# A change to a kernel

A Trainium2 kernel in Tile for eight cores. Each change is traced through the code before it is run; then its result is given, and at the end why.

## The inputs

From the reference program:

~~~python
kernel_name = 'mk_seq_preln_d1_jaxref_r8_8495e8'
~~~

The reference program's inputs, by name, type and shape, before any split over the cores:

~~~text
L0_attn_x: bfloat16 [4, 1024, 256]
L0_attn_z: bfloat16 [4, 256, 256]
L0_attn_W_bc: bfloat16 [128, 256]
L0_attn_W_dt: bfloat16 [256, 64]
L0_attn_b_dt: bfloat16 [256]
L0_attn_A_log: bfloat16 [256, 32]
L0_attn_D_param: bfloat16 [256]
L0_ffn_conv_w: bfloat16 [256, 2]
L0_ffn_Wq: bfloat16 [256, 128]
L0_ffn_Wk: bfloat16 [256, 128]
L0_ffn_Wv: bfloat16 [256, 256]
L0_ffn_Wg: bfloat16 [256, 256]
L0_ffn_router_w: bfloat16 [16, 16, 2]
L0_ffn_Wout: bfloat16 [256, 256]
~~~

## The kernel

This version passes the check below.

~~~python
import math
from contextlib import ExitStack
import concourse.bass as bass
from concourse import mybir
from concourse.libnrt import (
    PhysicalAddress,
    get_dma_mask_from_physical,
    logical_to_physical_core_id,
)
F32 = mybir.dt.float32
BF = mybir.dt.bfloat16
HF = mybir.dt.float16
OP = mybir.AluOpType
ACT = mybir.ActivationFunctionType
AX = mybir.AxisListType
ENG = mybir.EngineType
GROUPS = [list(range(8))]
EPS = 1e-5
NG = 32
def input_shard_spec():
    return {
        "L0_attn_x": (("core_a", "core_b"), None, None),
        "L0_attn_W_dt": ("hbm", None),
        "L0_attn_b_dt": ("hbm",),
        "L0_attn_A_log": ("hbm", None),
        "L0_attn_D_param": ("hbm",),
    }
def kernel(tc, ins, outs):
    nc = tc.nc
    V, S, G, T = nc.vector, nc.scalar, nc.gpsimd, nc.tensor
    out = outs[0]
    x = ins["L0_attn_x"]
    with ExitStack() as st:
        P = st.enter_context(tc.tile_pool(name="cst", bufs=1))
        PS = st.enter_context(tc.tile_pool(name="ps", bufs=1, space=bass.MemoryType.PSUM))
        early = st.enter_context(ExitStack())
        F = early.enter_context(tc.tile_pool(name="front", bufs=1))
        L = early.enter_context(tc.tile_pool(name="loop", bufs=3))
        psf = st.enter_context(ExitStack())
        PF = psf.enter_context(tc.tile_pool(name="psf", bufs=1, space=bass.MemoryType.PSUM))
        st.enter_context(tc.manual_schedule(engines={ENG.PE, ENG.Activation, ENG.DVE, ENG.Pool, ENG.SP}))
        def bank(i, name, dt=F32):
            return (PS if i < 4 else PF).tile([128, 512 if dt == F32 else 1024], dt, name=name, tag=f"b{i}")
        yrecv = P.tile([128, 8, 128], F32, name="yrecv")
        PIECES = ((0, 1), (1, 2), (2, 3), (3, 4))
        evs = [P.tile([128, 8, 256 * (b - a)], BF, name=f"ev{a}") for a, b in PIECES]
        S.preload_act_table_set("natural_log_exp_and_others")
        xb = P.tile([128, 8, 256], BF, name="xb")
        xr = x[0].rearrange("(c p) d -> p c d", p=128)
        wbc = F.tile([128, 256], BF, name="wbc")
        wdt = F.tile([128, 64], BF, name="wdt")
        alog = F.tile([128, 32], BF, name="alog")
        bdr = F.tile([128, 2, 128], BF, name="bdr")
        nc.sync.dma_start(out=wbc[:], in_=ins["L0_attn_W_bc"][:, :])
        nc.scalar.dma_start(out=wdt[:], in_=ins["L0_attn_W_dt"][:, :])
        for j in range(4):
            (nc.sync if j % 2 == 0 else nc.scalar).dma_start(
                out=xb[:, 2 * j : 2 * j + 2], in_=xr[:, 2 * j : 2 * j + 2]
            )
        nc.scalar.dma_start(
            out=bdr[:, 0], in_=ins["L0_attn_b_dt"][:].unsqueeze(0).broadcast_to([128, 128])
        )
        nc.sync.dma_start(
            out=alog[:], in_=ins["L0_attn_A_log"][:, :]
        )
        nc.sync.dma_start(
            out=bdr[:, 1], in_=ins["L0_attn_D_param"][:].unsqueeze(0).broadcast_to([128, 128])
        )
        idb = F.tile([128, 128], BF, name="idb")
        idf = P.tile([128, 128], F32, name="idf")
        zer = F.tile([128, 512], HF, name="zer")
        G.memset(zer[:], 0.0)
        for t in (idb, idf):
            G.memset(t[:], 0.0)
            G.affine_select(
                out=t[:], in_=t[:], compare_op=OP.not_equal, fill=1.0, base=0,
                pattern=[[-1, 128]], channel_multiplier=1,
            )
        eps = P.tile([128, 1], F32, name="eps")
        G.memset(eps[:], EPS)
        off = (V.partition_id() % 2) * 128
        off_g = (G.partition_id() % 2) * 128
        idh = P.tile([128, 128], HF, name="idh")
        V.tensor_copy(out=idh[:], in_=idb[:])
        ktr = [F.tile([128, 1024], HF, name=f"kt{i}") for i in range(4)]
        for t in ktr:
            G.memset(t[:, 0:1], 0.0)
        dD = F.tile([128, 128], BF, name="dD")
        dsel = F.tile([8, 8, 128], F32, name="dsel")
        wsum = F.tile([128, 1], F32, name="wsum")
        V.tensor_reduce(out=wsum[:], in_=wbc[:], axis=AX.X, op=OP.add)
        V.tensor_scalar(out=wsum[:], in0=wsum[:], scalar1=1.0 / 256, scalar2=None, op0=OP.mult)
        wcf = F.tile([128, 256], F32, name="wcf")
        V.tensor_scalar(out=wcf[:], in0=wbc[:], scalar1=wsum[:], scalar2=None, op0=OP.subtract)
        warm = bank(7, "warm")
        def spin(n):
            for _ in range(n):
                T.matmul(warm[:], zer[:, 0:128], zer[:], start=True, stop=True)
        spin(5)
        pw = bank(6, "pw", BF)
        pc = bank(4, "pc")
        pt = bank(5, "pt")
        T.transpose(pw[0:64, 0:128], wdt[:], idb[:])
        spin(1)
        wdtT = F.tile([64, 128], F32, name="wdtT")
        V.tensor_copy(out=wdtT[:], in_=pw[0:64, 0:128])
        for k in range(2):
            T.transpose(pt[:, 128 * k : 128 * k + 128], wcf[:, 128 * k : 128 * k + 128], idf[:])
        for k in range(2):
            T.matmul(
                pc[:, 128 * k : 128 * k + 128], wcf[0:64, 128 * k : 128 * k + 128], wdtT[:],
                start=True, stop=True,
            )
        wall = F.tile([128, 2, 2, 192], HF, name="wall")
        ptv = pt[:, 0:256].rearrange("p (k n) -> p k n", k=2)[:, :, 64:128]
        pcv = pc[:, 0:256].rearrange("p (k n) -> p k n", k=2)
        wf = F.tile([128, 2, 192], F32, name="wf")
        S.copy(out=wf[:, :, 128:192], in_=ptv)
        S.copy(out=wf[:, :, 0:128], in_=pcv)
        G.tensor_copy(out=wall[:, 0], in_=wf[:])
        G.tensor_tensor(out=wall[:, 1], in0=wf[:], in1=wall[:, 0], op=OP.subtract)
        st6 = F.tile([128, 8, 6], F32, name="st6")
        mv = F.tile([128, 8, 2], F32, name="mv")
        v8 = F.tile([128, 8], F32, name="v8")
        lv = F.tile([128, 8], F32, name="lv")
        rstd = P.tile([128, 8], F32, name="rstd")
        r2 = F.tile([128, 8], F32, name="r2")
        std = F.tile([128, 8], F32, name="std")
        nmean = F.tile([128, 8], F32, name="nmean")
        def stats(cs):
            for c in cs:
                V.bn_stats(out=st6[:, c], in_=xb[:, c])
                if c:
                    V.bn_aggr(out=mv[:, c - 1], in_=st6[:, c - 1])
        stats((0, 1, 2, 3, 4))
        stats((5, 6, 7))
        V.bn_aggr(out=mv[:, 7], in_=st6[:, 7])
        V.tensor_scalar(out=v8[:], in0=mv[:, :, 1], scalar1=EPS, scalar2=None, op0=OP.add)
        V.tensor_scalar(out=nmean[:], in0=mv[:, :, 0], scalar1=-1.0, scalar2=None, op0=OP.mult)
        xT = F.tile([128, 2, 1024], BF, name="xT")
        for j in range(4):
            pk = PS.tile([128, 2, 512], BF, name=f"pk{j}", tag=f"b{j}")
            for c in (2 * j, 2 * j + 1):
                for k in range(2):
                    T.transpose(
                        pk[:, k, 128 * (c % 2) : 128 * (c % 2) + 128], xb[:, c, 128 * k : 128 * k + 128], idb[:]
                    )
            if j == 3:
                V.tensor_copy(out=xT[:, :, 256 * j : 256 * j + 256], in_=pk[:, :, 0:256])
            else:
                S.copy(out=xT[:, :, 256 * j : 256 * j + 256], in_=pk[:, :, 0:256])
            if j == 1:
                aneg = P.tile([128, 32], F32, name="aneg")
                S.activation(aneg[:], alog[:], ACT.Exp)
                G.tensor_scalar(out=aneg[:], in0=aneg[:], scalar1=-1.0, scalar2=None, op0=OP.mult)
        S.activation(lv[:], v8[:], ACT.Ln)
        S.activation(rstd[:], lv[:], ACT.Exp, scale=-0.5)
        S.activation(r2[:], lv[:], ACT.Exp, scale=-1.0)
        S.preload_act_table(ACT.Softplus)
        pd = [bank((4, 5, 6, 7)[i], f"pd{i}") for i in range(4)]
        def pdv(c):
            return pd[c // 2][:, 128 * (c % 2) : 128 * (c % 2) + 128]
        def by_position(o, c, lo, hi):
            n = 0
            for a in range(2):
                for k in range(2):
                    T.matmul(
                        o, xT[:, k, 128 * c : 128 * c + 128], wall[:, a, k, lo:hi],
                        start=(n == 0), stop=(n == 3), skip_group_check=True,
                    )
                    n += 1
        for c in range(8):
            by_position(pdv(c), c, 0, 128)
        bct = F.tile([128, 8, 64], F32, name="bct")
        pbc = bank(0, "pbc")
        for c in range(8):
            by_position(pbc[:, 64 * c : 64 * c + 64], c, 128, 192)
        dtT = F.tile([128, 1024], F32, name="dtT")
        zd = F.tile([128, 8, 128], F32, name="zd")
        d32 = F.tile([128, 8, 128], F32, name="d32")
        xcr = F.tile([128, 8, 128], F32, name="xcr")
        duh = F.tile([128, 8, 128], HF, name="duh")
        nmT = F.tile([8, 128], F32, name="nmT")
        cl1 = F.tile([128, 8], HF, name="cl1")
        clr = F.tile([1, 1024], HF, name="clr")
        clb = F.tile([128, 1024], HF, name="clb")
        dBs, dCs = {}, {}
        def diag(ds, g, col, name):
            ds[g] = L.tile([128, 8, 128], HF, name=name)
            G.affine_select(
                out=ds[g][:], in_=bct[:, :, col : col + 1].broadcast_to([128, 8, 128]), compare_op=OP.is_equal,
                fill=0.0, base=0, pattern=[[0, 8], [-1, 128]], channel_multiplier=1,
            )
        def diag_b(g):
            diag(dBs, g, g, "dB")
        def diag_c(g):
            diag(dCs, g, 32 + g, "dC")
        def centre(eng, off, c):
            eng.tensor_scalar(
                out=xcr[:, c], in0=xb[:, c, bass.ds(off, 128)], scalar1=nmean[:, c : c + 1],
                scalar2=r2[:, c : c + 1], op0=OP.add, op1=OP.mult,
            )
        ptd = [bank(2 + h, f"ptd{h}") for h in range(2)]
        for h in range(2):
            for c in range(4 * h, 4 * h + 4):
                V.scalar_tensor_tensor(
                    out=zd[:, c], in0=pdv(c), scalar=rstd[:, c : c + 1], in1=bdr[:, 0],
                    op0=OP.mult, op1=OP.add,
                )
            S.activation(d32[:, 4 * h : 4 * h + 4], zd[:, 4 * h : 4 * h + 4], ACT.Softplus)
            for c in range(4):
                T.transpose(ptd[h][:, 128 * c : 128 * c + 128], d32[:, 4 * h + c], idf[:])
        S.preload_act_table(ACT.Exp)
        for c in range(6):
            centre(G, off_g, c)
        pbv = pbc[:].rearrange("p (c n) -> p c n", c=8)
        def delta_u(h):
            cs = slice(4 * h, 4 * h + 4)
            V.tensor_tensor(out=duh[:, cs], in0=d32[:, cs], in1=xcr[:, cs], op=OP.mult)
        delta_u(0)
        V.tensor_copy(out=bct[:, :, 0:32], in_=pbv[:, :, 0:32])
        dBs[0] = L.tile([128, 8, 128], HF, name="dB")
        for h in range(2):
            G.affine_select(
                out=dBs[0][:, 4 * h : 4 * h + 4], in_=bct[:, 4 * h : 4 * h + 4, 0:1].broadcast_to([128, 4, 128]),
                compare_op=OP.is_equal, fill=0.0, base=0, pattern=[[0, 4], [-1, 128]], channel_multiplier=1,
            )
        for c in range(6, 8):
            centre(V, off, c)
        delta_u(1)
        V.tensor_copy(out=bct[:, :, 32:64], in_=pbv[:, :, 32:64])
        diag_b(1)
        pnm = bank(1, "pnm")
        T.transpose(pnm[0:8, 0:128], nmean[:], idf[:])
        psf.close()
        psw = st.enter_context(ExitStack())
        PW = psw.enter_context(
            tc.tile_pool(name="psw", bufs=2, space=bass.MemoryType.PSUM, reuse_waits="tile")
        )
        ats, wps, kTs = {}, {}, {}
        def decay(g):
            ats[g] = L.tile([128, 1024], HF, name="at")
            S.activation(ats[g][:], dtT[:], ACT.Exp, scale=aneg[:, g : g + 1])
        def inject(g):
            wps[g] = PW.tile([128, 1024], F32, name="wp", tag="wp")
            for c in range(8):
                T.matmul(
                    wps[g][:, 128 * c : 128 * c + 128], duh[:, c], dBs[g][:, c], start=True, stop=True,
                    skip_group_check=True,
                )
        def scan(g):
            V.tensor_tensor_scan(
                out=ktr[g % 4][:, 1:1024], data0=wps[g][:, 0:1023], data1=ats[g][:, 1:1024], initial=0.0,
                op0=OP.add, op1=OP.mult,
            )
        def scan_half(g, h):
            cut = 512 if g == 0 else 640
            k, a, b = ktr[g % 4], cut * h, 1024 if h else cut
            V.tensor_tensor_scan(
                out=k[:, max(a, 1) : b], data0=wps[g][:, max(a, 1) - 1 : b - 1], data1=ats[g][:, max(a, 1) : b],
                initial=k[:, a - 1 : a] if h else 0.0, op0=OP.add, op1=OP.mult,
            )
        def turn(g):
            if g < NG - 2:
                pk = bank(2, f"kT{g}", HF)
            else:
                pk = PW.tile([128, 2048], HF, name="kTl", tag="wp")
            k = ktr[g % 4]
            for c in range(8):
                T.transpose(pk[:, 128 * c : 128 * c + 128], k[:, 128 * c : 128 * c + 128], idh[:])
            kTs[g] = L.tile([128, 8, 128], HF, name="kTs")
            S.copy(out=kTs[g][:].rearrange("p c d -> p (c d)"), in_=pk[:, 0:1024])
        def sums_turned(g):
            for c in range(8):
                T.matmul(
                    ypv(c), dCs[g][:, c], kTs[g][:, c],
                    start=False, stop=False, skip_group_check=True,
                )
        inject(0)
        for g in range(2):
            ats[g] = L.tile([128, 1024], HF, name="at")
            for h in range(2):
                S.activation(ats[g][:, 512 * h : 512 * h + 512], ptd[h][:], ACT.Exp, scale=aneg[:, g : g + 1])
        for h in range(2):
            S.copy(out=dtT[:, 512 * h : 512 * h + 512], in_=ptd[h][:])
        S.copy(out=nmT[:], in_=pnm[0:8, 0:128])
        for h in range(2):
            scan_half(0, h)
        off_s = (S.partition_id() % 2) * 128
        inject(1)
        yp = []
        def ypv(c):
            r, i = (0, c) if c < 4 else (c // 2 - 1, c % 2)
            return yp[r][:, 128 * i : 128 * i + 128]
        due = F.tile([128, 8, 128], F32, name="due")
        xst = F.tile([128, 4, 128], F32, name="xst")
        gbc = F.tile([128, 8, 32], F32, name="gbc")
        gt_ = F.tile([128, 8], F32, name="gt_")
        half = T.partition_id() % 2
        MEANS = (7, 8, 9, 10, 11, 13, 15, 17)
        def own(step):
            if step == 0:
                G.affine_select(
                    out=dD[:], in_=bdr[:, 1], compare_op=OP.is_equal, fill=0.0, base=0, pattern=[[-1, 128]],
                    channel_multiplier=1,
                )
            elif step == 4:
                G.affine_select(
                    out=dsel[:], in_=bdr[0:8, 1].unsqueeze(1).broadcast_to([8, 8, 128]), compare_op=OP.is_equal, fill=0.0,
                    base=0, pattern=[[-1, 8], [0, 128]], channel_multiplier=1,
                )
            elif step == 2:
                G.tensor_tensor(out=gbc[:], in0=bct[:, :, 0:32], in1=bct[:, :, 32:64], op=OP.mult)
                G.tensor_tensor(out=std[:], in0=v8[:], in1=rstd[:], op=OP.mult)
            elif step == 5:
                V.tensor_reduce(out=gt_[:], in_=gbc[:], axis=AX.X, op=OP.add)
            elif step in (8, 12, 16, 20):
                cs = slice(step // 2 - 4, step // 2 - 2)
                G.tensor_tensor(out=due[:, cs], in0=d32[:, cs], in1=xcr[:, cs], op=OP.mult)
            if 3 <= step < 7:
                c = step - 3
                S.mul(out=xst[:, c], in_=xb[:, c, bass.ds(off_s, 128)], mul=std[:, c : c + 1])
                for a in (2 * c, 2 * c + 1):
                    T.matmul(
                        ypv(a), xT[:, bass.ds(half, 1), 128 * a : 128 * a + 128].rearrange("p o t -> p (o t)"), dD[:],
                        start=False, stop=False, skip_group_check=True,
                    )
            if step in MEANS:
                c = MEANS.index(step)
                T.matmul(ypv(c), nmT[:], dsel[:, c], start=False, stop=False, skip_group_check=True)
            if step in (19, 21, 23, 25):
                c = (step - 19) // 2
                T.matmul(ypv(c), idf[:], xst[:, c], start=False, stop=False, skip_group_check=True)
            if 10 <= step < 26 and step % 2 == 0:
                c = step // 2 - 5
                S.mul(out=due[:, c], in_=due[:, c], mul=gt_[:, c : c + 1])
            if 12 <= step < 28 and step % 2 == 0:
                c = step // 2 - 6
                T.matmul(ypv(c), idf[:], due[:, c], start=False, stop=False, skip_group_check=True)
        wk = P.tile([128, 2, 128], BF, name="wk")
        wv = P.tile([128, 2, 256], BF, name="wv")
        wq = P.tile([128, 2, 128], BF, name="wq")
        wg = P.tile([128, 2, 256], BF, name="wg")
        wo = P.tile([128, 2, 256], BF, name="wo")
        rw = P.tile([128, 256, 2], BF, name="rw")
        cwb = P.tile([128, 2, 2], BF, name="cwb")
        cwf = P.tile([128, 2, 2], F32, name="cwf")
        wgp = P.tile([128, 2, 16, 16], BF, name="wgp")
        wkr = P.tile([128, 4, 2, 128], HF, name="wkr")
        wkl = P.tile([128, 4, 2, 128], HF, name="wkl")
        rc = P.tile([128, 3, 64, 4], F32, name="rc")
        rs = P.tile([128, 3, 64, 4], F32, name="rs")
        xr_ = P.tile([128, 3, 32, 2, 4], F32, name="xr_")
        mask = P.tile([128, 4, 4, 16], F32, name="mask")
        def wload(t, key):
            nc.sync.dma_start(out=t[:], in_=ins[key][:, :].rearrange("(k p) n -> p k n", p=128))
        def load_ffn_a():
            wload(wk, "L0_ffn_Wk")
            wload(wv, "L0_ffn_Wv")
            nc.sync.dma_start(
                out=rw[:].rearrange("p d r -> p (d r)"),
                in_=ins["L0_ffn_router_w"][:, :, :].flatten().unsqueeze(0).broadcast_to([128, 512]),
            )
            nc.sync.dma_start(out=cwb[:], in_=ins["L0_ffn_conv_w"][:, :].rearrange("(k p) r -> p k r", p=128))
        def load_ffn_b():
            wload(wq, "L0_ffn_Wq")
            wload(wg, "L0_ffn_Wg")
            wop = ins["L0_ffn_Wout"][:, :].rearrange("(h e) n -> e h n", e=16)
            for k in range(2):
                nc.sync.dma_start(out=wo[:, k], in_=wop[8 * k : 8 * k + 8])
        def prep_steps():
            S.copy(out=cwf[:], in_=cwb[:])
            yield
            S.copy(out=wkr[:, 0], in_=wk[:])
            yield
            for k in range(2):
                S.copy(out=wgp[:, k], in_=wg[:, k].rearrange("p (h e) -> p e h", e=16))
                yield
            wk3 = wk[:].rearrange("p k (h i) -> p (k h) i", i=4)
            for dl in range(3):
                yield dl
                for i in range(4):
                    ang = (dl + 1) / 10000.0 ** (i / 4.0)
                    S.mul(out=rc[:, dl, :, i], in_=wk3[:, :, i], mul=math.cos(ang))
                    yield
                    S.mul(out=rs[:, dl, :, i], in_=wk3[:, :, i], mul=math.sin(ang))
                    yield
        rd = P.tile([128, 256], F32, name="rd")
        wvr = P.tile([128, 2, 256], F32, name="wvr")
        def rotate(dl):
            c4 = rc[:, dl].rearrange("p (h r) i -> p h r i", r=2)
            s4 = rs[:, dl].rearrange("p (h r) i -> p h r i", r=2)
            G.tensor_tensor(out=xr_[:, dl, :, 0], in0=c4[:, :, 0], in1=s4[:, :, 1], op=OP.add)
            G.tensor_tensor(out=xr_[:, dl, :, 1], in0=c4[:, :, 1], in1=s4[:, :, 0], op=OP.subtract)
        def rotated(dl):
            return xr_[:, dl].rearrange("p h r i -> p (h r i)")
        def rotate_hi(dl):
            S.copy(out=wkr[:, dl + 1].rearrange("p k n -> p (k n)"), in_=rotated(dl))
        def rotate_lo(dl):
            G.tensor_tensor(
                out=wkl[:, dl + 1].rearrange("p k n -> p (k n)"), in0=rotated(dl),
                in1=wkr[:, dl + 1].rearrange("p k n -> p (k n)"), op=OP.subtract,
            )
        prep = prep_steps()
        for g in range(NG):
            if 0 < g < NG - 1:
                scan(g)
            if g:
                turn(g - 1)
            if g + 2 < NG:
                decay(g + 2)
            if g + 2 < NG:
                diag_b(g + 2)
            if g < NG - 1:
                diag_c(g)
            if 2 <= g + 1 < NG:
                inject(g + 1)
            if g == 5:
                G.tensor_copy(out=cl1[:], in_=bct[:, :, 63])
                for c in range(8):
                    nc.sync.dma_start(out=clr[:, 128 * c : 128 * c + 128], in_=cl1[:, c : c + 1])
                nc.sync.dma_start(out=clb[:], in_=clr[:].unsqueeze(1).broadcast_to([1, 128, 1024]))
            if g == 1:
                yp.extend(bank(r, f"yp{r}") for r in (0, 1, 3))
                for t in yp:
                    T.matmul(t[:], zer[:, 0:128], zer[:], start=True, stop=False, skip_group_check=True)
            own(g)
            if g >= 2:
                sums_turned(g - 2)
            if g == NG - 1:
                sums_turned(g - 1)
            if g == 2:
                load_ffn_a()
            if g == 4:
                load_ffn_b()
            if g == 11:
                cc = st.enter_context(
                    tc.collective(replica_groups=GROUPS, shared_outs=[yrecv[:]] + [e[:] for e in evs], sems=5)
                )
            if 8 <= g < 30 and next(prep) == 2:
                raise AssertionError
        G.tensor_tensor(out=rd[:], in0=rw[:, :, 0], in1=rw[:, :, 1], op=OP.subtract)
        G.tensor_tensor(out=wvr[:], in0=wv[:], in1=rd[:].unsqueeze(1).broadcast_to([128, 2, 256]), op=OP.mult)
        last = NG - 1
        z = L.tile([128, 1024], HF, name="z")
        def read_last(eng, a, b):
            eng.tensor_tensor(out=z[:, a:b], in0=ktr[last % 4][:, a:b], in1=clb[:, a:b], op=OP.mult)
        scan_half(last, 0)
        read_last(G, 0, 384)
        read_last(V, 384, 640)
        scan_half(last, 1)
        read_last(V, 640, 1024)
        for dl in range(2):
            rotate(dl)
        ysend = P.tile([128, 8, 128], F32, name="ysend")
        for c in range(8):
            T.matmul(
                ypv(c), z[:, 128 * c : 128 * c + 128], idh[:], start=False, stop=True, skip_group_check=True
            )
        for c in range(8):
            if c >= 4:
                V.scalar_tensor_tensor(
                    out=ysend[:, c], in0=ypv(c), scalar=rstd[:, c : c + 1], in1=xb[:, c, bass.ds(off, 128)],
                    op0=OP.mult, op1=OP.add,
                )
            else:
                S.mul(out=ysend[:, c], in_=ypv(c), mul=rstd[:, c : c + 1])
        for _ in prep:
            pass
        S.preload_act_table_set("natural_log_exp_and_others")
        for dl in range(2):
            rotate_hi(dl)
        inc = cc.remote_dma_broadcast_einops(
            yrecv[:], ysend[:], remote_sem=cc.sems[0], rearrange="R P S F -> S P R F"
        )
        cc.wait_inc(cc.sems[0], inc, acquire=[yrecv[:]])
        x1 = yrecv[:].rearrange("p (l f) d -> p l (f d)", l=4)
        early.close()
        psw.close()
        PF = st.enter_context(tc.tile_pool(name="psz", bufs=1, space=bass.MemoryType.PSUM, reuse_waits="tile"))
        Q = st.enter_context(tc.tile_pool(name="tail", bufs=1, reuse_waits="tile"))
        kb = [bank(4 + l, f"kb{l}") for l in range(4)]
        def spin2(n, o=None):
            for _ in range(n):
                T.matmul((o or kb[3])[:], idh[:], wv[:].rearrange("p k n -> p (k n)"), start=True, stop=True)
        spin2(20)
        rotate(2)
        rotate_hi(2)
        for dl in range(3):
            rotate_lo(dl)
        wdf = Q.tile([128, 2, 16], F32, name="wdf")
        wvm = Q.tile([128, 32], F32, name="wvm")
        wv3 = wv[:].rearrange("p k (h e) -> p (k h) e", e=16)
        V.tensor_reduce(out=wvm[:], in_=wv3, axis=AX.X, op=OP.add)
        V.tensor_reduce(
            out=wdf[:].rearrange("p k h -> p (k h)"),
            in_=wvr[:].rearrange("p k (h e) -> p (k h) e", e=16), axis=AX.X, op=OP.add,
        )
        V.tensor_scalar(out=wvm[:], in0=wvm[:], scalar1=1.0 / 16, scalar2=None, op0=OP.mult)
        wd = Q.tile([128, 2, 16], HF, name="wd")
        V.tensor_copy(out=wd[:], in_=wdf[:])
        wvc = Q.tile([128, 2, 16, 16], HF, name="wvc")
        for k in range(2):
            V.tensor_tensor(
                out=wvc[:, k].rearrange("p e h -> p h e"), in0=wv3[:, 16 * k : 16 * k + 16],
                in1=wvm[:, 16 * k : 16 * k + 16].unsqueeze(2).broadcast_to([128, 16, 16]), op=OP.subtract,
            )
        s26 = Q.tile([128, 4, 6], F32, name="s26")
        mv2 = Q.tile([128, 4, 2], F32, name="mv2")
        rs2 = Q.tile([128, 4], F32, name="rs2")
        lv2 = Q.tile([128, 4], F32, name="lv2")
        xn = Q.tile([128, 4, 256], F32, name="xn")
        for h in range(2):
            sl = slice(2 * h, 2 * h + 2)
            for l in (2 * h, 2 * h + 1):
                V.bn_stats(out=s26[:, l], in_=x1[:, l])
            for l in (2 * h, 2 * h + 1):
                V.bn_aggr(out=mv2[:, l], in_=s26[:, l])
            S.activation(lv2[:, sl], mv2[:, sl, 1], ACT.Ln, bias=eps[:])
            S.activation(rs2[:, sl], lv2[:, sl], ACT.Exp, scale=-0.5)
        for l in range(4):
            V.tensor_scalar(
                out=xn[:, l], in0=x1[:, l], scalar1=mv2[:, l, 0:1], scalar2=rs2[:, l : l + 1],
                op0=OP.subtract, op1=OP.mult,
            )
        S.preload_act_table(ACT.Silu)
        G.memset(mask[:], 0.0)
        for l in range(4):
            G.memset(mask[:, l, 0 : l + 1], 1.0)
        m0 = Q.tile([128, 2, 384], F32, name="m0")
        xcv = Q.tile([128, 2, 512], F32, name="xcv")
        xs = Q.tile([128, 2, 512], F32, name="xs")
        xsT = Q.tile([128, 2, 2, 512], HF, name="xsT")
        px = [bank(k, f"px{k}")[:, 0:384] for k in range(2)]
        px3 = bank(2, "px3")
        for l in range(4):
            for k in range(2):
                o_ = px[k][:, 128 * l : 128 * l + 128] if l < 3 else px3[:, 128 * k : 128 * k + 128]
                T.transpose(o_, xn[:, l, 128 * k : 128 * k + 128], idf[:])
        spin2(9)
        for k in (1, 0):
            for o_, i_, tap in ((m0[:, k], px[k], 0), (xcv[:, k, 0:128], px[k][:, 0:128], 1)):
                if k:
                    V.tensor_scalar(out=o_, in0=i_, scalar1=cwf[:, k, tap : tap + 1], scalar2=None, op0=OP.mult)
                else:
                    S.mul(out=o_, in_=i_, mul=cwf[:, k, tap : tap + 1])
        for k in (1, 0):
            for a, b, i_ in ((128, 384, px[k][:, 128:384]), (384, 512, px3[:, 128 * k : 128 * k + 128])):
                V.scalar_tensor_tensor(
                    out=xcv[:, k, a:b], in0=i_, scalar=cwf[:, k, 1:2], in1=m0[:, k, a - 128 : b - 128],
                    op0=OP.mult, op1=OP.add,
                )
        for k in (1, 0):
            S.activation(xsT[:, 0, k], xcv[:, k], ACT.Silu)
        for k in (1, 0):
            S.activation(xs[:, k], xcv[:, k], ACT.Silu)
        def proj(o, l, *terms, first=True, last=True):
            n, end = 0, 2 * len(terms) - 1
            for a, w_ in terms:
                for k in range(2):
                    T.matmul(
                        o, xsT[:, a, k, 128 * l : 128 * l + 128], w_(k), start=(first and n == 0),
                        stop=(last and n == end), skip_group_check=True,
                    )
                    n += 1
        def keys(l, m, part):
            dl = l - m
            hi = lambda k: wkr[:, dl, k]
            terms = [[(0, hi)], [(1, hi)]]
            if dl:
                terms[0].append((0, lambda k: wkl[:, dl, k]))
            proj(kb[l][:, 128 * m : 128 * m + 128], m, *terms[part], first=part == 0 and m == 0, last=part == 1)
        pdl = bank(3, "pdl")[:, 0:64]
        pq = bank(2, "pq")
        pv = [bank(i, f"pv{i}") for i in range(2)]
        for l in range(4):
            proj(pdl[:, 16 * l : 16 * l + 16], l, (0, lambda k: wd[:, k]))
        rt = Q.tile([128, 4, 16], F32, name="rt")
        for k in (1, 0):
            V.tensor_tensor(out=xsT[:, 1, k], in0=xs[:, k], in1=xsT[:, 0, k], op=OP.subtract)
        V.tensor_scalar(out=rt[:].rearrange("p l h -> p (l h)"), in0=pdl, scalar1=0.0, scalar2=None, op0=OP.is_ge)
        def values(i):
            for l in (2 * i, 2 * i + 1):
                proj(
                    pv[i][:, 256 * (l % 2) : 256 * (l % 2) + 256], l,
                    (0, lambda k: wvc[:, k].rearrange("p e h -> p (e h)")),
                )
        for part in range(2):
            for l in range(4):
                proj(
                    pq[:, 128 * l : 128 * l + 128], l, (part, lambda k: wq[:, k]), first=part == l == 0,
                    last=part == 1,
                )
            for l in range(2):
                for m in range(l + 1):
                    keys(l, m, part)
            values(part)
        pg = [bank(2 + i, f"pg{i}") for i in range(2)]
        for l in (2, None, 3):
            if l is None:
                for g in range(4):
                    proj(
                        pg[g // 2][:, 256 * (g % 2) : 256 * (g % 2) + 256], g,
                        (0, lambda k: wgp[:, k].rearrange("p e h -> p (e h)")),
                    )
            else:
                for m in range(l + 1):
                    for part in range(2):
                        keys(l, m, part)
        q = Q.tile([128, 4, 128], F32, name="q")
        th = Q.tile([128, 64], F32, name="th")
        vv = Q.tile([128, 4, 256], HF, name="vv")
        sg = Q.tile([128, 4, 256], HF, name="sg")
        eq = Q.tile([128, 4, 4, 16], F32, name="eq")
        cnt = Q.tile([128, 4, 16], F32, name="cnt")
        inv = Q.tile([128, 4, 16], F32, name="inv")
        ws = Q.tile([128, 4, 16], F32, name="ws")
        ew = Q.tile([128, 4, 4, 16], F32, name="ew")
        S.activation(th[:], pdl, ACT.Abs)
        S.activation(th[:], th[:], ACT.Tanh, scale=0.5)
        V.tensor_tensor(
            out=eq[:], in0=rt[:].unsqueeze(1).broadcast_to([128, 4, 4, 16]),
            in1=rt[:].unsqueeze(2).broadcast_to([128, 4, 4, 16]), op=OP.is_equal,
        )
        G.tensor_tensor(out=eq[:], in0=eq[:], in1=mask[:], op=OP.mult)
        G.tensor_tensor(out=cnt[:], in0=eq[:, :, 0], in1=eq[:, :, 1], op=OP.add)
        G.tensor_tensor(out=inv[:], in0=eq[:, :, 2], in1=eq[:, :, 3], op=OP.add)
        G.tensor_tensor(out=cnt[:], in0=cnt[:], in1=inv[:], op=OP.add)
        S.activation(q[:].rearrange("p l d -> p (l d)"), pq[:], ACT.Silu)
        for i in range(2):
            S.copy(out=vv[:, 2 * i : 2 * i + 2].rearrange("p l d -> p (l d)"), in_=pv[i][:])
        for i in range(2):
            S.activation(sg[:, 2 * i : 2 * i + 2].rearrange("p l d -> p (l d)"), pg[i][:], ACT.Silu)
        S.preload_act_table_set("natural_log_exp_and_others")
        prod = Q.tile([128, 4, 4, 128], F32, name="prod")
        qk = Q.tile([128, 4, 4, 16], F32, name="qk")
        wgt = Q.tile([128, 4, 4, 16], HF, name="wgt")
        wvt = Q.tile([128, 10, 16, 16], HF, name="wvt")
        sq = Q.tile([128, 4, 256], BF, name="sq")
        rso = Q.tile([128, 4, 16], HF, name="rso")
        grs = Q.tile([128, 4, 16, 16], HF, name="grs")
        gt = Q.tile([128, 4, 256], HF, name="gt")
        gT = Q.tile([128, 4, 2, 128], HF, name="gT")
        fin = Q.tile([128, 1024], BF, name="fin")
        po, var = {}, {}
        def prod_(l):
            n = l + 1
            V.tensor_tensor(
                out=prod[:, l, 0:n], in0=kb[l][:, 0 : 128 * n].rearrange("p (m d) -> p m d", d=128),
                in1=q[:, l : l + 1].broadcast_to([128, n, 128]), op=OP.mult,
            )
        def red(l):
            n = l + 1
            V.tensor_reduce(
                out=qk[:, l, 0:n].rearrange("p m h -> p (m h)"),
                in_=prod[:, l, 0:n].rearrange("p m (h e) -> p (m h) e", e=8), axis=AX.X, op=OP.add,
            )
        def wgt_(l):
            n = l + 1
            V.scalar_tensor_tensor(
                out=wgt[:, l, 0:n], in0=qk[:, l, 0:n], scalar=0.5 * 8.0 ** -0.5, in1=ew[:, l, 0:n],
                op0=OP.mult, op1=OP.mult,
            )
        def wvt_(l):
            n, b0 = l + 1, l * (l + 1) // 2
            V.tensor_tensor(
                out=wvt[:, b0 : b0 + n],
                in0=vv[:, 0:n].rearrange("p m (e h) -> p m e h", h=16),
                in1=wgt[:, l, 0:n].unsqueeze(2).broadcast_to([128, n, 16, 16]), op=OP.mult,
            )
        def mm(l):
            n, b0 = l + 1, l * (l + 1) // 2
            pb = bank((0, 1, 4, 5)[l], f"po{l}")
            po[l], var[l] = pb[:, 0:256], pb[:, 256:272]
            for m in range(n):
                T.matmul(
                    po[l], idh[:], wvt[:, b0 + m].rearrange("p e h -> p (e h)"), start=(m == 0), stop=(m == l),
                    skip_group_check=True,
                )
        def square(l):
            S.activation(sq[:, l], po[l], ACT.Square, scale=0.25)
        idn = Q.tile([128, 128], BF, name="idn")
        G.tensor_copy(out=idn[:], in_=idh[:])
        warm2 = bank(3, "warm2")
        def variance(l):
            for e in range(16):
                T.matmul(
                    var[l], idn[:], sq[:, l, 16 * e : 16 * e + 16], start=(e == 0), stop=(e == 15),
                    skip_group_check=True,
                )
        lv3 = Q.tile([128, 4, 16], F32, name="lv3")
        def norm(l):
            S.activation(lv3[:, l], var[l], ACT.Ln, bias=eps[:])
            S.activation(rso[:, l], lv3[:, l], ACT.Exp, scale=-0.5)
        def grs_(l):
            V.tensor_tensor(
                out=grs[:, l], in0=sg[:, l].rearrange("p (e h) -> p e h", h=16),
                in1=rso[:, l].unsqueeze(1).broadcast_to([128, 16, 16]), op=OP.mult,
            )
        def gt_l(l):
            V.tensor_tensor(
                out=gt[:, l], in0=po[l], in1=grs[:, l].rearrange("p e h -> p (e h)"), op=OP.mult,
            )
        def send(i):
            a, b = PIECES[i]
            for arm in tc.SwitchCoreId([ENG.Pool, ENG.SP]):
                me = arm.logical % 8
                cores = [logical_to_physical_core_id(arm.logical - me + r, arm.node_id_4) for r in range(8)]
                to = PhysicalAddress.from_phys(cores[0], node_id=arm.node_id_4)
                masks = [get_dma_mask_from_physical(c, cores[0]) for c in cores]
                if me:
                    cc.remote_dma(
                        evs[i][:, me], fin[:, 256 * a : 256 * b], remote_sem=cc.sems[1 + i], pid=to.pnc,
                        routing_id=to.rid, dma_engine_mask=masks[me],
                    )
                else:
                    for l in range(a, b):
                        nc.sync.dma_start(out=out[l, 0:128], in_=fin[:, 256 * l : 256 * l + 256])
                    cc.wait_inc(
                        cc.sems[1 + i], sum(m.bit_count() for m in masks[1:]), acquire=[evs[i][:]]
                    )
                    for l in range(a, b):
                        nc.sync.dma_start(
                            out=out[l, 128:1024].rearrange("(c p) d -> p c d", p=128),
                            in_=evs[i][:, 1:8, 256 * (l - a) : 256 * (l - a) + 256],
                        )
        def flip(l0, n, b1):
            pgt = bank(b1, f"pgt{l0}", HF)
            for l in range(l0, l0 + n):
                for k in range(2):
                    c0 = 256 * (l - l0) + 128 * k
                    T.transpose(pgt[:, c0 : c0 + 128], gt[:, l, 128 * k : 128 * k + 128], idh[:])
            S.copy(out=gT[:, l0 : l0 + n].rearrange("p l k t -> p (l k t)"), in_=pgt[:, 0 : 256 * n])
        def project(l0, n, b2):
            pf = bank(b2, f"pf{l0}")
            for l in range(l0, l0 + n):
                for k in range(2):
                    T.matmul(
                        pf[:, 256 * (l - l0) : 256 * (l - l0) + 256], gT[:, l, k], wo[:, k], start=(k == 0),
                        stop=(k == 1), skip_group_check=True,
                    )
            return pf
        def add(l0, n, pf):
            V.tensor_tensor(
                out=fin[:, 256 * l0 : 256 * (l0 + n)], in0=pf[:, 0 : 256 * n],
                in1=x1[:, l0 : l0 + n].rearrange("p l d -> p (l d)"), op=OP.add,
            )
        prod_(0)
        prod_(1)
        red(0)
        red(1)
        V.reciprocal(out=inv[:], in_=cnt[:])
        prod_(2)
        V.scalar_tensor_tensor(
            out=ws[:], in0=th[:].rearrange("p (l h) -> p l h", l=4), scalar=1.0, in1=inv[:], op0=OP.add, op1=OP.mult
        )
        for a in (0, 2):
            G.tensor_tensor(
                out=ew[:, a : a + 2], in0=eq[:, a : a + 2],
                in1=ws[:, a : a + 2].unsqueeze(2).broadcast_to([128, 2, 4, 16]), op=OP.mult,
            )
        red(2)
        wgt_(0)
        wgt_(1)
        wvt_(0)
        mm(0)
        wvt_(1)
        mm(1)
        square(0)
        square(1)
        variance(0)
        variance(1)
        wgt_(2)
        prod_(3)
        wvt_(2)
        mm(2)
        spin2(2, warm2)
        red(3)
        norm(0)
        norm(1)
        square(2)
        grs_(0)
        wgt_(3)
        gt_l(0)
        flip(0, 1, 6)
        variance(2)
        wvt_(3)
        mm(3)
        norm(2)
        pf0 = project(0, 1, 7)
        square(3)
        grs_(1)
        gt_l(1)
        flip(1, 1, 3)
        add(0, 1, pf0)
        send(0)
        variance(3)
        norm(3)
        grs_(2)
        gt_l(2)
        pf1 = project(1, 1, 0)
        flip(2, 1, 6)
        add(1, 1, pf1)
        send(1)
        grs_(3)
        pf2 = project(2, 1, 1)
        gt_l(3)
        flip(3, 1, 3)
        pf3 = project(3, 1, 7)
        add(2, 1, pf2)
        send(2)
        add(3, 1, pf3)
        send(3)
~~~

## The check

Each version is built for the chip and then run in the instruction-level simulator with its race detector on. The run must end, and the outputs must be finite and agree with the reference within bounds. A version can fail by a data race, a semaphore race, a deadlock, NaN or inf, wrong values, a read of memory that it has not written, or a refusal by the build. The simulator fills memory that was never written with NaN and refuses most reads of bytes that still belong to an earlier tile. Tile gives a tile its slot at its first write; tiles of one tag take their slots in the order in which the code first writes them, while other ready work may be reordered; a deadlock over slots is found when the kernel is built.

## Change 1, to the kernel above

~~~diff
--- before.py
+++ after.py
@@ -351,7 +351,7 @@
         rc = P.tile([128, 3, 64, 4], F32, name="rc")
         rs = P.tile([128, 3, 64, 4], F32, name="rs")
         xr_ = P.tile([128, 3, 32, 2, 4], F32, name="xr_")
-        mask = P.tile([128, 4, 4, 16], F32, name="mask")
+        mask = P.tile([128, 4, 4, 16], HF, name="mask")
         def wload(t, key):
             nc.sync.dma_start(out=t[:], in_=ins[key][:, :].rearrange("(k p) n -> p k n", p=128))
         def load_ffn_a():
@@ -575,7 +575,7 @@
         pv = [bank(i, f"pv{i}") for i in range(2)]
         for l in range(4):
             proj(pdl[:, 16 * l : 16 * l + 16], l, (0, lambda k: wd[:, k]))
-        rt = Q.tile([128, 4, 16], F32, name="rt")
+        rt = Q.tile([128, 4, 16], HF, name="rt")
         for k in (1, 0):
             V.tensor_tensor(out=xsT[:, 1, k], in0=xs[:, k], in1=xsT[:, 0, k], op=OP.subtract)
         V.tensor_scalar(out=rt[:].rearrange("p l h -> p (l h)"), in0=pdl, scalar1=0.0, scalar2=None, op0=OP.is_ge)
@@ -594,15 +594,17 @@
             for l in range(2):
                 for m in range(l + 1):
                     keys(l, m, part)
-            values(part)
+            if part == 0:
+                values(0)
         pg = [bank(2 + i, f"pg{i}") for i in range(2)]
-        for l in (2, None, 3):
+        for l in (None, 2, 3):
             if l is None:
                 for g in range(4):
                     proj(
                         pg[g // 2][:, 256 * (g % 2) : 256 * (g % 2) + 256], g,
                         (0, lambda k: wgp[:, k].rearrange("p e h -> p (e h)")),
                     )
+                values(1)
             else:
                 for m in range(l + 1):
                     for part in range(2):
@@ -611,7 +613,7 @@
         th = Q.tile([128, 64], F32, name="th")
         vv = Q.tile([128, 4, 256], HF, name="vv")
         sg = Q.tile([128, 4, 256], HF, name="sg")
-        eq = Q.tile([128, 4, 4, 16], F32, name="eq")
+        eq = Q.tile([128, 4, 4, 16], HF, name="eq")
         cnt = Q.tile([128, 4, 16], F32, name="cnt")
         inv = Q.tile([128, 4, 16], F32, name="inv")
         ws = Q.tile([128, 4, 16], F32, name="ws")
@@ -622,16 +624,18 @@
             out=eq[:], in0=rt[:].unsqueeze(1).broadcast_to([128, 4, 4, 16]),
             in1=rt[:].unsqueeze(2).broadcast_to([128, 4, 4, 16]), op=OP.is_equal,
         )
-        G.tensor_tensor(out=eq[:], in0=eq[:], in1=mask[:], op=OP.mult)
-        G.tensor_tensor(out=cnt[:], in0=eq[:, :, 0], in1=eq[:, :, 1], op=OP.add)
-        G.tensor_tensor(out=inv[:], in0=eq[:, :, 2], in1=eq[:, :, 3], op=OP.add)
-        G.tensor_tensor(out=cnt[:], in0=cnt[:], in1=inv[:], op=OP.add)
+        V.tensor_tensor(out=eq[:], in0=eq[:], in1=mask[:], op=OP.mult)
+        V.tensor_reduce(out=cnt[:], in_=eq[:].rearrange("p l m h -> p l h m"), axis=AX.X, op=OP.add)
+        V.reciprocal(out=inv[:], in_=cnt[:])
+        V.scalar_tensor_tensor(
+            out=ws[:], in0=th[:].rearrange("p (l h) -> p l h", l=4), scalar=1.0, in1=inv[:], op0=OP.add, op1=OP.mult
+        )
+        for a in (0, 2):
+            G.tensor_tensor(
+                out=ew[:, a : a + 2], in0=eq[:, a : a + 2],
+                in1=ws[:, a : a + 2].unsqueeze(2).broadcast_to([128, 2, 4, 16]), op=OP.mult,
+            )
         S.activation(q[:].rearrange("p l d -> p (l d)"), pq[:], ACT.Silu)
-        for i in range(2):
-            S.copy(out=vv[:, 2 * i : 2 * i + 2].rearrange("p l d -> p (l d)"), in_=pv[i][:])
-        for i in range(2):
-            S.activation(sg[:, 2 * i : 2 * i + 2].rearrange("p l d -> p (l d)"), pg[i][:], ACT.Silu)
-        S.preload_act_table_set("natural_log_exp_and_others")
         prod = Q.tile([128, 4, 4, 128], F32, name="prod")
         qk = Q.tile([128, 4, 4, 16], F32, name="qk")
         wgt = Q.tile([128, 4, 4, 16], HF, name="wgt")
@@ -670,7 +674,7 @@
             )
         def mm(l):
             n, b0 = l + 1, l * (l + 1) // 2
-            pb = bank((0, 1, 4, 5)[l], f"po{l}")
+            pb = bank((4, 5, 0, 1)[l], f"po{l}")
             po[l], var[l] = pb[:, 0:256], pb[:, 256:272]
             for m in range(n):
                 T.matmul(
@@ -681,7 +685,6 @@
             S.activation(sq[:, l], po[l], ACT.Square, scale=0.25)
         idn = Q.tile([128, 128], BF, name="idn")
         G.tensor_copy(out=idn[:], in_=idh[:])
-        warm2 = bank(3, "warm2")
         def variance(l):
             for e in range(16):
                 T.matmul(
@@ -745,69 +748,68 @@
                 out=fin[:, 256 * l0 : 256 * (l0 + n)], in0=pf[:, 0 : 256 * n],
                 in1=x1[:, l0 : l0 + n].rearrange("p l d -> p (l d)"), op=OP.add,
             )
+        def vcopy(i):
+            S.copy(out=vv[:, 2 * i : 2 * i + 2].rearrange("p l d -> p (l d)"), in_=pv[i][:])
+        def gate(i):
+            S.activation(sg[:, 2 * i : 2 * i + 2].rearrange("p l d -> p (l d)"), pg[i][:], ACT.Silu)
+        vcopy(0)
         prod_(0)
-        prod_(1)
         red(0)
-        red(1)
-        V.reciprocal(out=inv[:], in_=cnt[:])
-        prod_(2)
-        V.scalar_tensor_tensor(
-            out=ws[:], in0=th[:].rearrange("p (l h) -> p l h", l=4), scalar=1.0, in1=inv[:], op0=OP.add, op1=OP.mult
-        )
-        for a in (0, 2):
-            G.tensor_tensor(
-                out=ew[:, a : a + 2], in0=eq[:, a : a + 2],
-                in1=ws[:, a : a + 2].unsqueeze(2).broadcast_to([128, 2, 4, 16]), op=OP.mult,
-            )
-        red(2)
         wgt_(0)
-        wgt_(1)
         wvt_(0)
         mm(0)
+        prod_(1)
+        red(1)
+        wgt_(1)
         wvt_(1)
+        gate(0)
+        gate(1)
+        S.preload_act_table_set("natural_log_exp_and_others")
+        square(0)
+        variance(0)
         mm(1)
-        square(0)
+        vcopy(1)
         square(1)
-        variance(0)
         variance(1)
+        norm(0)
+        norm(1)
+        prod_(2)
+        red(2)
         wgt_(2)
-        prod_(3)
+        grs_(0)
+        gt_l(0)
+        flip(0, 1, 2)
         wvt_(2)
         mm(2)
-        spin2(2, warm2)
+        square(2)
+        pf0 = project(0, 1, 3)
+        variance(2)
+        grs_(1)
+        gt_l(1)
+        add(0, 1, pf0)
+        send(0)
+        flip(1, 1, 6)
+        norm(2)
+        prod_(3)
+        pf1 = project(1, 1, 7)
         red(3)
-        norm(0)
-        norm(1)
-        square(2)
-        grs_(0)
         wgt_(3)
-        gt_l(0)
-        flip(0, 1, 6)
-        variance(2)
+        add(1, 1, pf1)
+        send(1)
         wvt_(3)
         mm(3)
-        norm(2)
-        pf0 = project(0, 1, 7)
         square(3)
-        grs_(1)
-        gt_l(1)
-        flip(1, 1, 3)
-        add(0, 1, pf0)
-        send(0)
+        grs_(2)
+        gt_l(2)
+        flip(2, 1, 2)
         variance(3)
         norm(3)
-        grs_(2)
-        gt_l(2)
-        pf1 = project(1, 1, 0)
-        flip(2, 1, 6)
-        add(1, 1, pf1)
-        send(1)
+        pf2 = project(2, 1, 3)
         grs_(3)
-        pf2 = project(2, 1, 1)
-        gt_l(3)
-        flip(3, 1, 3)
-        pf3 = project(3, 1, 7)
         add(2, 1, pf2)
         send(2)
+        gt_l(3)
+        flip(3, 1, 6)
+        pf3 = project(3, 1, 7)
         add(3, 1, pf3)
         send(3)
~~~

### Trace

1. Hunks in order.
 - `mask`, `rt` and `eq` go from F32 to HF, shapes unchanged.
 - `values(1)`, which writes `pv1` in bank 1, moves from the `part` loop to after the `pg` projections. These now precede `keys` for l=2 and l=3.
 - The masked product and the count leave Pool for Vector. The count becomes one `tensor_reduce`. `reciprocal`, `ws` and `ew` move up.
 - The block of copies into `vv`, Silus into `sg` and the table preload is removed. It returns as `vcopy`, `gate` and one preload.
 - `mm` takes banks (4, 5, 0, 1) instead of (0, 1, 4, 5).
 - `warm2` and its spin go.
 - The closing sequence is reordered, with flips on banks 2, 6, 2, 6 and projections on 3, 7, 3, 7.

2. Are the new dtypes legal and exact? `rt` and `eq` hold 0 or 1 and `mask` holds 0 or 1, all exact in fp16. `rt` is an SBUF output read from `pdl` in PSUM, so no narrow PSUM write arises. `ew` multiplies HF `eq` by F32 `ws` on Pool into F32. Neither operand is in PSUM, and the elementwise path computes in fp32. All operands start at partition 0, so the Trainium skill's VectorE warning about two SBUF inputs in different quadrants is not met.

3. Does the reduce count correctly? `eq[:].rearrange("p l m h -> p l h m")` has partition plus three free dims (4, 16, 4) and reduces m. The output `cnt` is [128, 4, 16] in F32, so no low-precision accumulator exists. For l=0 the mask leaves m=0, where `rt` is compared with itself, giving 1. For l=3 four terms are summed, the m=3 one always 1. `cnt` is at least 1 and the reciprocal is finite. `inv` was formerly scratch for the second half of the count; it is now written once, by `V.reciprocal`, before `ws` reads it.

4. Can Vector stall for ever on `ws` at its new place? It reads `th`, written by `S.activation(th[:], th[:], ACT.Tanh, scale=0.5)`. That follows Abs of `pdl`, which needs only `xsT[:, 0]` and `wd`. Scalar's queue before it holds the Silus of `xcv`. None needs a Vector instruction placed after `ws`. Pool then does `ew` and the `idn` copy; `wgt_(0)` and `variance(0)` come later. No cycle.

5. Does projecting `pg` earlier close a cycle on the PE? `pg0` takes bank 2 from `pq`, whose reader is the `q` Silu; `pg1` takes bank 3 from `pdl`, read by `rt` and Abs. Scalar reaches Abs, Tanh and the `q` Silu without needing `pg`, `values(1)` or later keys. `pq` is finished in the part=1 loop, whose `xsT[:, 1]` comes from Vector before `rt`. So the PE waits there and is released. `values(1)` then writes `pv1` over `px1`, whose readers ran before the Silus.

6. Are `vv` and `sg` written before use? `vcopy(0)` fills l=0,1. `wvt_(0)` reads `vv[:, 0:1]` and `wvt_(1)` reads `vv[:, 0:2]`. `vcopy(1)` precedes `wvt_(2)`, which reads `vv[:, 0:3]`. Both gates come before `grs_(0)`. The gates are Silu with only a copy between them and the `q` Silu; the single preload of `natural_log_exp_and_others` follows them and precedes every `norm`. The table order is sound.

7. Bank handovers, by tag:
 - b4: `kb0` to `po0`; `prod_(0)` precedes `mm(0)`.
 - b5: `kb1` to `po1`; `prod_(1)` precedes `mm(1)`.
 - b0: `pv0` to `po2`; `vcopy(0)` is the reader.
 - b1: `pv1` to `po3`; `vcopy(1)` is the reader.
 - b2: `pg0`, `pgt0`, `pgt2`; readers `gate(0)`, then the copy in `flip(0, 1, 2)`.
 - b3: `pg1`, `pf0`, `pf2`; readers `gate(1)`, then `add(0)`.
 - b6: `kb2`, `pgt1`, `pgt3`; readers `prod_(2)`, then flip 1's copy.
 - b7: `kb3`, `pf1`, `pf3`; readers `prod_(3)`, then `add(1)`.

 Each reader is issued in the code before the next owner's first write. A handover can still deadlock if that reader waits behind a later PE instruction, so the queues must be run.

8. First trips. PE: `mm(0)`, `variance(0)`, `mm(1)`, `variance(1)`, flip 0. Scalar: `vcopy(0)`, gates, `square(0)`, `vcopy(1)`, `square(1)`, `norm(0)`, `norm(1)`, flip 0's copy. Vector: product chain 0, chain 1, then `prod_(2)`, `red(2)`, `wgt_(2)`, `grs_(0)`, `gt_l(0)`. `mm(0)` needs `wvt_(0)`; `square(0)` needs `mm(0)`; `variance(0)` needs `square(0)`. `mm(1)` needs `wvt_(1)`, which waits for none of these. `grs_(0)` needs `norm(0)`, met once `variance(1)` has let Scalar pass. Every wait points backwards.

9. Middle. PE: `mm(2)`, project 0, `variance(2)`, flip 1, project 1. The closest wait is project 1: its first write to bank 7 needs `prod_(3)`. On Vector `prod_(3)` stands behind `wvt_(2)`, `grs_(1)`, `gt_l(1)` and `add(0)`. `add(0)` needs project 0, which precedes flip 1 on the PE. Scalar's `norm(2)` stands after flip 1's copy, and needs `variance(2)`, issued before flip 1. `prod_(3)` waits for no later PE work. `add(1)` then follows `red(3)` and `wgt_(3)`.

10. Last. PE: `mm(3)`, flip 2, `variance(3)`, project 2, flip 3, project 3. Scalar: `square(3)`, flip 2's copy, `norm(3)`, flip 3's copy. Vector: `wvt_(3)`, `grs_(2)`, `gt_l(2)`, `grs_(3)`, `add(2)`, `gt_l(3)`, `add(3)`. Flip 2 needs `gt_l(2)`, which needs `norm(2)`, already past. `grs_(3)` needs `norm(3)`, which needs `variance(3)`; that stands after flip 2 but not after anything waiting on `grs_(3)`. Closed.

11. PSUM flags and collisions. `var[l]` shares a bank with `po[l]`, and its start at e=0 clears the written-bits of the bank. By the Trainium skill's PSUM page bits are cleared, not data, and `po[l]` is complete since `square(l)` has already read it. `gt_l(l)` reads the bank on Vector only after `rso` from `norm(l)` on Scalar, so the two reads are ordered. Other banks change hands only after their readers.

12. Sends. `add(i)` precedes `send(i)` for i=0..3, with unchanged slices of `fin`, one semaphore per piece and unchanged counts. After `send(0)` no Pool compute remains, as `ew` and `idn` are earlier. A wait inside an arm cannot hold back a later add. The removed `spin2(2, warm2)` produced nothing that is read.

13. Weighing. No fault was found. The riskiest new access is `pf1` taking bank 7 from `kb3` late in the sequence, closed by `prod_(3)` standing just before `pf1 = project(1, 1, 7)` and depending on no later PE instruction. Smaller doubt rests on the builder accepting the permuted fp16 reduce, which writes F32. The forecast is a pass.

Verdict before the run: it passes the check (chance of passing: 89 in 100).

### Result

The version passed the check.

## Why change 1 passed

A near version deadlocked:

~~~text
concourse.bass_interp.DeadlockException: Deadlock detected!
Tile pf0_1951 (needed by I-1952, InstMatmult from kernel.py::742) is waiting for a slot of tag 'b7' of pool 'psz' (bufs=1); all of that tag's slots are held by kb3_1645.
If the tiles on a line above must be live at the same time, raise bufs= for their tag or give some of them another tag.
Core 0, ins I-1953, InstMatmult from kernel.py::742 deadlocked waiting for instruction I-1952, InstMatmult from kernel.py::742 to start in instruction I-1953
Core 0, ins I-1954, InstMatmult from kernel.py::691 deadlocked waiting for instruction I-1953, InstMatmult from kernel.py::742 to start in instruction I-1954
[cut]
~~~

From that version to this one:

~~~diff
--- before.py
+++ after.py
@@ -675,5 +675,5 @@
         def mm(l):
             n, b0 = l + 1, l * (l + 1) // 2
-            pb = bank((0, 1, 4, 5)[l], f"po{l}")
+            pb = bank((4, 5, 0, 1)[l], f"po{l}")
             po[l], var[l] = pb[:, 0:256], pb[:, 256:272]
             for m in range(n):
@@ -686,5 +686,4 @@
         idn = Q.tile([128, 128], BF, name="idn")
         G.tensor_copy(out=idn[:], in_=idh[:])
-        warm2 = bank(3, "warm2")
         def variance(l):
             for e in range(16):
@@ -780,9 +779,9 @@
         grs_(0)
         gt_l(0)
-        flip(0, 1, 6)
+        flip(0, 1, 2)
         wvt_(2)
         mm(2)
         square(2)
-        pf0 = project(0, 1, 7)
+        pf0 = project(0, 1, 3)
         variance(2)
         grs_(1)
@@ -790,8 +789,8 @@
         add(0, 1, pf0)
         send(0)
-        flip(1, 1, 3)
+        flip(1, 1, 6)
         norm(2)
         prod_(3)
-        pf1 = project(1, 1, 0)
+        pf1 = project(1, 1, 7)
         red(3)
         wgt_(3)
@@ -803,13 +802,13 @@
         grs_(2)
         gt_l(2)
-        flip(2, 1, 6)
+        flip(2, 1, 2)
         variance(3)
         norm(3)
-        pf2 = project(2, 1, 1)
+        pf2 = project(2, 1, 3)
         grs_(3)
         add(2, 1, pf2)
         send(2)
         gt_l(3)
-        flip(3, 1, 3)
+        flip(3, 1, 6)
         pf3 = project(3, 1, 7)
         add(3, 1, pf3)
~~~

The tightest place is bank 7. `kb3` holds tag `b7` until `prod_(3)`, its only reader, has run on Vector. The next owner's first write must therefore not be something that `prod_(3)` waits for. The message supplies the rule: with `bufs=1` a tile waits for its slot until the holder is released.

The near version wrote `pf0 = project(0, 1, 7)`. Its Vector order put `add(0, 1, pf0)` before `prod_(3)`. So I-1952 waited for `kb3`'s slot, `kb3` waited for `prod_(3)`, and `prod_(3)` stood behind the add that needs `pf0`. I-1953, the same source line, and I-1954, likely `variance(2)`, queued behind it on the PE.

Here `pf0 = project(0, 1, 3)` takes bank 3 instead. That bank's holder `pg1` is released by `gate(1)`, far earlier on Scalar. Bank 7 goes to `pf1 = project(1, 1, 7)`, written after `prod_(3)` in the code, and nothing ahead of `prod_(3)` on Vector needs `pf1`: `add(1, 1, pf1)` comes later. The start kernel could keep `pf0` in bank 7 because there `prod_(3)` stood before `add(0, 1, pf0)` and before that projection.

On a chip. No chip run of this version is shown, and a pass in the simulator leaves that open.

The trace in hindsight. Step 9 decided it: it singled out project 1 on bank 7, placed `prod_(3)` behind `add(0)`, and showed that `add(0)` needs only project 0. Step 7's bank table, recounted, holds.

Step 8 is false in one clause: "met once `variance(1)` has let Scalar pass". `norm(0)` stands before `norm(1)` on Scalar; it needs `variance(0)` and, ahead of it in the queue, `square(1)`, which needs `mm(1)`. `variance(1)` gates only `norm(1)`. The conclusion is unaffected.

The pass settles the doubt in step 13: the builder accepts the permuted fp16 `tensor_reduce` writing F32 `cnt`. No step rested on left-out lines.

To carry over. When a change reorders engine queues or reassigns single-buffered PSUM banks, find for each new owner the last reader of the old one, and check that neither that reader nor anything ahead of it on its own queue needs the new owner's result or other PE work queued behind the new owner's first write.
